# A change to a kernel

A Trainium2 kernel in Tile for eight cores. Each change is traced through the code before it is run; then its result is given, and at the end why.

## The inputs

From the reference program:

~~~python
kernel_name = 'mk_seq_preln_d1_jaxref_r8_94be7d'
_drawn_inputs = setup_float32
def setup_float32(seed: int=0):
    np.random.seed(seed)
    _w = jnp.asarray
    def _L0_attn_setup():
        import jax, jax.numpy as jnp
        import numpy as np
        D_MODEL = 128
        NUM_HEADS = 16
        DEPTH = D_MODEL // NUM_HEADS
        def _split_heads(t, B, S):
            return t.reshape(B, S, NUM_HEADS, DEPTH).transpose(0, 2, 1, 3)
        key = jax.random.key(0)
        ks = jax.random.split(key, 5)
        B, S = (2, 256)
        scale = 1.0 / np.sqrt(D_MODEL)
        return {'x': jax.random.normal(ks[0], (B, S, D_MODEL), dtype=jnp.float32), 'wq': jax.random.normal(ks[1], (D_MODEL, D_MODEL), dtype=jnp.float32) * scale, 'wk': jax.random.normal(ks[2], (D_MODEL, D_MODEL), dtype=jnp.float32) * scale, 'wv': jax.random.normal(ks[3], (D_MODEL, D_MODEL), dtype=jnp.float32) * scale, 'wo': jax.random.normal(ks[4], (D_MODEL, D_MODEL), dtype=jnp.float32) * scale, 'bo': jnp.zeros((D_MODEL,), dtype=jnp.float32)}
    _L0_attn_in = _L0_attn_setup()
    def _L0_ffn_setup():
        import jax, jax.numpy as jnp
        import numpy as np
        TOP_K = 2
        def _mlp(x, w_fc, w_proj):
            return jnp.square(jax.nn.relu(x @ w_fc.T)) @ w_proj.T
        key = jax.random.key(0)
        ks = jax.random.split(key, 6)
        B, S, D, E = (4, 256, 128, 8)
        d_ff = 4 * D
        x = jax.random.normal(ks[0], (B, S, D), dtype=jnp.float32)
        router_w = jax.random.normal(ks[1], (E, D), dtype=jnp.float32) * 0.02
        w_fc = jax.random.normal(ks[2], (E, d_ff, D), dtype=jnp.float32) * 0.02
        w_proj = jax.random.normal(ks[3], (E, D, d_ff), dtype=jnp.float32) * 0.02
        shared_fc = jax.random.normal(ks[4], (d_ff, D), dtype=jnp.float32) * 0.02
        shared_proj = jax.random.normal(ks[5], (D, d_ff), dtype=jnp.float32) * 0.02
        return {'x': x, 'router_w': router_w, 'w_fc': w_fc, 'w_proj': w_proj, 'shared_fc': shared_fc, 'shared_proj': shared_proj}
    _L0_ffn_in = _L0_ffn_setup()
    _d = {'L0_attn_x': _L0_attn_in['x'], 'L0_attn_wq': _L0_attn_in['wq'], 'L0_attn_wk': _L0_attn_in['wk'], 'L0_attn_wv': _L0_attn_in['wv'], 'L0_attn_wo': _L0_attn_in['wo'], 'L0_attn_bo': _L0_attn_in['bo'], 'L0_ffn_router_w': _L0_ffn_in['router_w'], 'L0_ffn_w_fc': _L0_ffn_in['w_fc'], 'L0_ffn_w_proj': _L0_ffn_in['w_proj'], 'L0_ffn_shared_fc': _L0_ffn_in['shared_fc'], 'L0_ffn_shared_proj': _L0_ffn_in['shared_proj']}
    _x0 = _d['L0_attn_x']
    _d['L0_attn_x'] = jax.random.normal(jax.random.fold_in(jax.random.key(0), 1), (32, 256, 128), dtype=_x0.dtype)
    del _x0
    return _d
def setup_float32(seed=0):
    import zlib
    import numpy as np
    out = dict(_drawn_inputs(seed))
    spreads = {'L0_attn_bo': (0.0, 0.1)}
    factors = {'L0_ffn_router_w': 3.234, 'L0_ffn_w_fc': 3.116, 'L0_ffn_w_proj': 2.854}
    for name, (base, spread) in spreads.items():
        noise = np.random.default_rng([zlib.crc32(name.encode()), seed]).standard_normal(out[name].shape)
        drawn = base * np.exp(spread * noise) if base else spread * noise
        out[name] = jnp.asarray(drawn.astype(out[name].dtype))
    for name, factor in factors.items():
        out[name] = (out[name] * factor).astype(out[name].dtype)
    return out
def setup_inputs():
    return {k: jnp.asarray(v).astype(jnp.bfloat16) for k, v in setup_float32(0).items()}
~~~

## The kernel

This version passes the check below.

~~~python
from concourse import bass, mybir
from concourse.libnrt import PhysicalAddress, get_dma_mask_from_physical, logical_to_physical_core_id
from concourse.masks import make_identity
BF = mybir.dt.bfloat16
F32 = mybir.dt.float32
ACTF = mybir.ActivationFunctionType
ALU = mybir.AluOpType
AX = mybir.AxisListType
NB = 4
D = 128
E = 8
SCALE = 1.0 / (8.0 ** 0.5)
def input_shard_spec():
    cores = ("core_a", "core_b", "hbm")
    return {
        "L0_attn_x": (cores, None, None),
        "L0_ffn_w_fc": (cores, None, None),
        "L0_ffn_w_proj": (cores, None, None),
    }
def _rank0_sends(tc, cc, dst, src, sem):
    for arm in tc.SwitchCoreId([mybir.EngineType.Pool], n=128):
        me = arm.logical % 8
        base = arm.logical - me
        root = _phys(base)
        if me:
            cc.remote_dma(dst[:, me], src, remote_sem=sem, pid=root.pnc, routing_id=root.rid,
                          dma_engine_mask=_mask(arm.logical, base))
        else:
            total = sum(bin(_mask(base + r, base)).count("1") for r in range(1, 8))
            cc.wait_entry_barrier(synchronizes=[dst[:]])
            cc.wait_inc(sem, total, acquire=[dst[:]])
def _phys(logical):
    return PhysicalAddress.from_phys(logical_to_physical_core_id(logical))
def _mask(src, dst):
    return get_dma_mask_from_physical(logical_to_physical_core_id(src), logical_to_physical_core_id(dst))
def kernel(tc, ins, outs):
    nc = tc.nc
    x, out = ins["L0_attn_x"], outs[0]
    with (
        tc.sbuf_pool(name="const", bufs=1) as cp,
        tc.sbuf_pool(name="work", bufs=2) as wp,
        tc.sbuf_pool(name="hid", bufs=4) as hp,
        tc.psum_pool(name="big", bufs=3) as pb,
        tc.psum_pool(name="acc", bufs=1) as pa,
        tc.tile_pool(name="dram", bufs=2, space=bass.MemoryType.DRAM) as dp,
    ):
        nc.scalar.preload_act_table_set("natural_log_exp_and_others")
        x_sb = cp.tile([128, NB, 2, D], BF, name="x_sb")
        wts = {}
        for n in ("wq", "wk", "wv", "wo"):
            wts[n] = cp.tile([D, D], BF, name=n)
        bo_b = cp.tile([128, D], BF, name="bo_b")
        rw = cp.tile([E, D], BF, name="rw")
        fc_nat = cp.tile([128, 2, 4, D], BF, name="fc_nat")
        pj_nat = cp.tile([128, 2, 512], BF, name="pj_nat")
        def ldw(eng, n):
            eng.dma_start(out=wts[n][:], in_=ins["L0_attn_" + n][:, :])
        nc.sync.dma_start(out=x_sb[:, 0], in_=x[0].rearrange("(p t) d -> p t d", t=2))
        ldw(nc.scalar, "wk")
        ldw(nc.sync, "wq")
        ldw(nc.scalar, "wv")
        ident = cp.tile([128, 128], BF, name="ident")
        make_identity(nc, ident[:])
        for b in range(1, NB):
            nc.sync.dma_start(out=x_sb[:, b], in_=x[b].rearrange("(p t) d -> p t d", t=2))
        nc.scalar.dma_start(out=fc_nat[:, 0], in_=ins["L0_ffn_w_fc"][0].rearrange("(p c) d -> p c d", c=4))
        nc.scalar.dma_start(out=pj_nat[:, 0], in_=ins["L0_ffn_w_proj"][0])
        nc.sync.dma_start(out=bo_b[:], in_=ins["L0_attn_bo"][None, :].to_broadcast([128, D]))
        ldw(nc.sync, "wo")
        nc.sync.dma_start(out=rw[:], in_=ins["L0_ffn_router_w"][:, :])
        nc.sync.dma_start(out=fc_nat[:, 1], in_=ins["L0_ffn_shared_fc"].rearrange("(p c) d -> p c d", c=4))
        nc.sync.dma_start(out=pj_nat[:, 1], in_=ins["L0_ffn_shared_proj"][:, :])
        eps = cp.tile([128, 1], F32, name="eps")
        nc.gpsimd.memset(eps[:], 1e-5)
        wqp = cp.tile([128, 2, 2, 128], BF, name="wqp")
        wkp = cp.tile([128, 2, 128], BF, name="wkp")
        nc.gpsimd.memset(wqp[:], 0.0)
        nc.gpsimd.memset(wkp[:], 0.0)
        wq4 = wts["wq"][:].rearrange("p (T g j d) -> p T g j d", T=2, g=4, j=2)
        wk4 = wts["wk"][:].rearrange("p (T gj d) -> p T gj d", T=2, d=8)
        wqp4 = wqp[:].rearrange("p T j (g jj d) -> p T j g jj d", g=4, jj=2)
        for j in range(2):
            nc.vector.tensor_copy(out=wqp4[:, :, j, :, j, 0:8], in_=wq4[:, :, :, j, :])
        nc.vector.tensor_copy(out=wkp[:].rearrange("p T (gj d) -> p T gj d", d=16)[:, :, :, 0:8], in_=wk4)
        kbi = cp.tile([128, 1], F32, name="kbi")
        nc.vector.reduce_sum(out=kbi[:], in_=ident[:].rearrange("p (a c) -> p a c", c=16)[:, :, 8], axis=AX.X)
        vm = cp.tile([128, NB, 2, 16, 32], BF, name="vm")
        nc.gpsimd.memset(vm[:], 0.0)
        onesm = cp.tile([128, 16, 32], BF, name="onesm")
        nc.gpsimd.memset(onesm[:], 0.0)
        for j in range(4):
            nc.gpsimd.memset(onesm[:].rearrange("p (g j) c -> p g j c", j=4)[:, :, j, 8 * j:8 * j + 8], 1.0)
        xb = cp.tile([128, NB, 2, D], F32, name="xb")
        rwT = cp.tile([D, E], BF, name="rwT")
        xnT = cp.tile([128, NB, 2, 128], BF, name="xnT")
        kT = cp.tile([128, 2, NB * 256], BF, name="kT")
        qT = cp.tile([128, 2, 2, NB * 256], BF, name="qT")
        wmine = cp.tile([128, 2, 1024], BF, name="wmine")
        wall = cp.tile([128, 8, 1024], BF, name="wall")
        def fcT(e, c):
            return (wmine[:, 1] if e == E else wall[:, e])[:, c * 128:(c + 1) * 128]
        def pjT(e, c):
            return (wmine[:, 1] if e == E else wall[:, e])[:, 512 + c * 128:512 + (c + 1) * 128]
        every = [cp.tile([128, 8, 2 * D], BF, name=f"every{b}") for b in range(NB)]
        def layernorm(src, dst, nt, tag):
            st = wp.tile([128, nt, 6], F32, tag=tag + "st", name="st")
            mv = wp.tile([128, nt, 2], F32, tag=tag + "mv", name="mv")
            for t in range(nt):
                nc.vector.bn_stats(out=st[:, t], in_=src[:, t])
                nc.vector.bn_aggr(out=mv[:, t], in_=st[:, t])
            rs = wp.tile([128, nt], F32, tag=tag + "rs", name="rs")
            nc.scalar.activation(out=rs[:], in_=mv[:, :, 1], func=ACTF.Ln, bias=eps[:])
            nc.scalar.activation(out=rs[:], in_=rs[:], func=ACTF.Exp, scale=-0.5)
            for t in range(nt):
                nc.vector.tensor_scalar(out=dst[:, t], in0=src[:, t], scalar1=mv[:, t, 0:1], scalar2=rs[:, t:t + 1],
                                        op0=ALU.subtract, op1=ALU.mult)
        xns = {}
        bank = [0]
        def bank_tile(name):
            bank[0] ^= 1
            return pa.tile([128, 512], F32, tag=("yp", "m")[bank[0]], name=name)
        def pro_ln(b):
            xns[b] = wp.tile([128, 2, D], BF, tag="xn", name="xn", bufs=4)
            layernorm(x_sb[:, b], xns[b], 2, "l1")
        def pro_t(b):
            pp = bank_tile("pp")
            tpv = pp[:].bitcast(BF)
            for t in range(2):
                nc.tensor.transpose(tpv[:, t * 128:(t + 1) * 128], xns[b][:, t], ident[:])
            nc.vector.tensor_copy(out=xnT[:, b].rearrange("p t n -> p (t n)"), in_=tpv[:, 0:256])
        def pro_k(b):
            xT = xnT[:, b].rearrange("p t n -> p (t n)")
            kp = bank_tile("kp")[:].rearrange("p (T n) -> p T n", T=2)
            for T in range(2):
                nc.tensor.matmul(kp[:, T], lhsT=wkp[:, T], rhs=xT, start=True, stop=True)
            nc.vector.tensor_scalar(out=kT[:, :, 256 * b:256 * b + 256], in0=kp, scalar1=kbi[:], scalar2=None, op0=ALU.add)
        def pro_q(b, T):
            xT = xnT[:, b].rearrange("p t n -> p (t n)")
            act = nc.scalar.copy if b == 0 else nc.vector.tensor_copy
            qp = bank_tile("qp")[:].rearrange("p (j n) -> p j n", j=2)
            for j in range(2):
                nc.tensor.matmul(qp[:, j], lhsT=wqp[:, T, j], rhs=xT, start=True, stop=True)
            act(out=qT[:, T, :, 256 * b:256 * b + 256], in_=qp)
        def pro_v(b):
            xT = xnT[:, b].rearrange("p t n -> p (t n)")
            vp = bank_tile("vp")
            for t in range(2):
                nc.tensor.matmul(vp[:, t * 128:(t + 1) * 128], lhsT=xT[:, t * 128:(t + 1) * 128], rhs=wts["wv"][:], start=True, stop=True)
            for t in range(2):
                vsrc = vp[:, t * 128:(t + 1) * 128].rearrange("p (g j d) -> p g j d", g=4, j=4)
                vd = vm[:, b, t]
                vd = bass.AP(tensor=vd.tensor, offset=vd.offset, ap=[vd.ap[0], [128, 4], [40, 4], [1, 8]])
                nc.vector.tensor_copy(out=vd, in_=vsrc)
        def weights(e):
            pv = pj_nat[:, e].rearrange("p (f c) -> p c f", c=4)
            for half in range(2):
                tpv = bank_tile("tpw")[:].bitcast(BF)
                for c in range(4):
                    nc.tensor.transpose(tpv[:, c * 128:(c + 1) * 128], pv[:, c] if half else fc_nat[:, e, c], ident[:])
                nc.vector.tensor_copy(out=wmine[:, e, half * 512:half * 512 + 512], in_=tpv[:, 0:512])
        def router_w():
            rpv = bank_tile("rps")[:].bitcast(BF)
            nc.tensor.transpose(rpv[:, 0:E], rw[:], ident[0:E, 0:E])
            nc.vector.tensor_copy(out=rwT[:], in_=rpv[:, 0:E])
        P_tiles = {}
        def att_scores(b, i):
            T, kt = i // 2, i % 2
            if i == 0:
                P_tiles[b] = wp.tile([128, 2, 16, 256], BF, tag="P", name="P")
            sps = [pb.tile([128, 2, 2, 256], F32, tag="big", name="sp") for _ in range(2)]
            for gg in range(2):
                for gp in range(2):
                    g = 2 * gp + gg
                    r = slice(32 * g, 32 * g + 32)
                    nc.tensor.matmul(sps[gp][:, gg], lhsT=kT[r, T, b * 256 + kt * 128:b * 256 + kt * 128 + 128],
                                     rhs=qT[r, T, :, b * 256:(b + 1) * 256], start=True, stop=True, tile_position=(32 * g, 0))
            for gp in range(2):
                h0 = 8 * T + 4 * gp
                nc.scalar.activation(out=P_tiles[b][:, kt, h0:h0 + 4].rearrange("p h q -> p (h q)"),
                                     in_=sps[gp][:].rearrange("p g j q -> p (g j q)"), func=ACTF.Exp, scale=SCALE)
        x1s = {}
        def att_out(b):
            P = P_tiles[b]
            nd = pa.tile([128, 2, 256], F32, tag="m", name="nd")
            for w in range(2):
                for j in range(4):
                    for kt in range(2):
                        for g in range(4):
                            h = 4 * g + j
                            lhs = vm[:, b, kt, h] if w == 0 else onesm[:, h]
                            nc.tensor.matmul(nd[32 * g:32 * g + 32, w], lhsT=lhs, rhs=P[:, kt, h],
                                             start=(j == 0 and kt == 0), stop=(j == 3 and kt == 1),
                                             tile_position=(0, 32 * g), skip_group_check=True)
            rec = wp.tile([128, 256], F32, tag="rec", name="rec")
            nc.scalar.activation(out=rec[:], in_=nd[:, 1], func=ACTF.Ln)
            nc.scalar.activation(out=rec[:], in_=rec[:], func=ACTF.Exp, scale=-1.0)
            cT = wp.tile([128, 256], BF, tag="cT", name="cT")
            nc.vector.tensor_mul(out=cT[:], in0=nd[:, 0], in1=rec[:])
            op = pa.tile([128, 512], F32, tag="m", name="op")
            for t in range(2):
                nc.tensor.matmul(op[:, t * 128:(t + 1) * 128], lhsT=cT[:, t * 128:(t + 1) * 128], rhs=wts["wo"][:], start=True, stop=True)
            x1 = wp.tile([128, 2, D], F32, tag="x1", name="x1", bufs=3)
            nc.vector.tensor_add(out=x1[:], in0=op[:, 0:256].rearrange("p (t d) -> p t d", t=2), in1=xb[:, b])
            x1s[b] = x1
        ffn_in = {}
        x2s = {}
        def ffn_prep(b):
            x1 = x1s[b]
            xn = wp.tile([128, 2, D], BF, tag="xn2", name="xn2")
            layernorm(x1, xn, 2, "l2")
            tp = pa.tile([128, 512], F32, tag="m", name="tp2")
            tpv = tp[:].bitcast(BF)
            for t in range(2):
                nc.tensor.transpose(tpv[:, t * 128:(t + 1) * 128], xn[:, t], ident[:])
            x2T = wp.tile([128, 2, 128], BF, tag="x2T", name="x2T")
            nc.vector.tensor_copy(out=x2T[:], in_=tpv[:, 0:256].rearrange("p (t n) -> p t n", t=2))
            lp = pa.tile([128, 512], F32, tag="m", name="lp")
            lg = lp[:, 0:16].rearrange("p (t e) -> p t e", t=2)
            for t in range(2):
                nc.tensor.matmul(lg[:, t], lhsT=x2T[:, t], rhs=rwT[:], start=True, stop=True)
            m8 = wp.tile([128, 2, E], F32, tag="m8", name="m8")
            for t in range(2):
                nc.vector.max(out=m8[:, t], in_=lg[:, t])
            dl = wp.tile([128, 2, E], F32, tag="dl", name="dl")
            nc.vector.tensor_sub(out=dl[:], in0=lg, in1=m8[:, :, 0:1].to_broadcast([128, 2, E]))
            mk = wp.tile([128, 2, E], F32, tag="mk", name="mk")
            nc.vector.tensor_tensor(out=mk[:], in0=lg, in1=m8[:, :, 1:2].to_broadcast([128, 2, E]), op=ALU.is_ge)
            ex = wp.tile([128, 2, 2, E], F32, tag="ex", name="ex")
            nc.scalar.activation(out=ex[:, 0], in_=dl[:], func=ACTF.Exp)
            nc.vector.tensor_mul(out=ex[:, 1], in0=mk[:], in1=ex[:, 0])
            zs = wp.tile([128, 2, 2], F32, tag="zs", name="zs")
            nc.vector.reduce_sum(out=zs[:], in_=ex[:], axis=AX.X)
            dn = wp.tile([128, 2], F32, tag="dn", name="dn")
            nc.vector.scalar_tensor_tensor(out=dn[:], in0=zs[:, 0], scalar=1e-9, in1=zs[:, 1], op0=ALU.mult, op1=ALU.max)
            nc.scalar.activation(out=dn[:], in_=dn[:], func=ACTF.Ln)
            nc.vector.tensor_sub(out=dl[:], in0=dl[:], in1=dn[:].unsqueeze(2).to_broadcast([128, 2, E]))
            nc.scalar.activation(out=dl[:], in_=dl[:], func=ACTF.Exp, scale=0.5)
            sq = wp.tile([128, 2, E], BF, tag="sq", name="sq")
            nc.vector.tensor_mul(out=sq[:], in0=dl[:], in1=mk[:])
            sp = pa.tile([128, 512], F32, tag="m", name="sqp")
            spv = sp[:].bitcast(BF)
            nc.tensor.transpose(spv[0:16, 0:128], sq[:].rearrange("p t e -> p (t e)"), ident[:])
            sqT = wp.tile([16, 128], BF, tag="sqT", name="sqT")
            nc.vector.tensor_copy(out=sqT[:], in_=spv[0:16, 0:128])
            sqd = dp.tile([16, 128], BF, tag="sqd", name="sqd")
            nc.sync.dma_start(out=sqd[:], in_=sqT[:])
            bc = wp.tile([128, 2, E, 128], BF, tag="bc", name="bc")
            nc.sync.dma_start(out=bc[:].rearrange("p t e n -> p (t e n)"),
                              in_=sqd[:].rearrange("r n -> (r n)").unsqueeze(0).to_broadcast([128, 2048]))
            xsT = wp.tile([128, 2, E + 1, 128], BF, tag="xsT", name="xsT")
            for t in range(2):
                nc.vector.tensor_mul(out=xsT[:, t, 0:E], in0=x2T[:, t:t + 1].to_broadcast([128, E, 128]), in1=bc[:, t])
            x2s[b] = x2T
            yp = pa.tile([128, 2, D], F32, tag="yp", name="yp")
            ffn_in[b] = (xsT, yp)
        def ffn_expert(b, i, e):
            xsT, yp = ffn_in[b]
            hps = pb.tile([128, 4, 256], F32, tag="big", name="hps")
            for c in range(4):
                nc.tensor.matmul(hps[:, c], lhsT=fcT(e, c), rhs=(x2s[b][:] if e == E else xsT[:, :, e]), start=True, stop=True)
            hr = hp.tile([128, 4, 256], BF, tag="hr", name="hr")
            hs = hp.tile([128, 4, 256], BF, tag="hs", name="hs")
            if i % 3 != 1:
                nc.scalar.activation(out=hr[:], in_=hps[:], func=ACTF.Relu)
            else:
                nc.vector.tensor_scalar_max(out=hr[:], in0=hps[:], scalar1=0.0)
            if i % 3 == 1:
                nc.gpsimd.tensor_mul(out=hs[:], in0=hr[:], in1=hr[:])
            else:
                nc.vector.tensor_mul(out=hs[:], in0=hr[:], in1=hr[:])
            hss[b, i] = hs
        hss = {}
        def ffn_y(b, i, e):
            yp = ffn_in[b][1]
            hs = hss[b, i]
            for c in range(4):
                for t in range(2):
                    nc.tensor.matmul(yp[:, t], lhsT=hs[:, c, t * 128:(t + 1) * 128], rhs=pjT(e, c),
                                     start=(i == 0 and c == 0 and t == 0), stop=(i == E and c == 3),
                                     skip_group_check=True)
        yo = cp.tile([128, NB, 2, D], BF, name="yo")
        def ffn_out(b):
            xsT, yp = ffn_in[b]
            nc.vector.tensor_add(out=yo[:, b], in0=yp[:], in1=x1s[b][:])
        order = [E] + list(range(E))
        def sends(b):
            _rank0_sends(tc, cc, every[b], yo[:, b].rearrange("p t d -> p (t d)"), cc.sems[b])
            nc.vector.tensor_copy(out=every[b][:, 0], in_=yo[:, b].rearrange("p t d -> p (t d)"))
            ov = out[:, :, :].rearrange("(r b) (p t) d -> b p r (t d)", r=8, t=2)
            (nc.sync if b % 2 else nc.scalar).dma_start(out=ov[b], in_=every[b][:])
        warm = cp.tile([128, 512], BF, name="warm")
        nc.vector.memset(warm[:], 0.0)
        wps = pa.tile([128, 512], F32, tag="m", name="wps")
        for _ in range(10):
            nc.tensor.matmul(wps[:], lhsT=warm[:, 0:128], rhs=warm[:], start=True, stop=True)
        pro_ln(0)
        pro_t(0)
        pro_k(0)
        pro_q(0, 0)
        pro_q(0, 1)
        def send_weights():
            with tc.collective(replica_groups=[list(range(8))], shared_outs=[wall[:]], sems=1) as cw:
                inc = cw.remote_dma_broadcast_einops(wall[:], wmine[:, 0], remote_sem=cw.sems[0], repeat="R p f -> S p R f")
                cw.wait_inc(cw.sems[0], inc, acquire=[wall[:]])
        def early(b):
            for t in range(2):
                nc.gpsimd.tensor_add(out=xb[:, b, t], in0=x_sb[:, b, t], in1=bo_b[:])
        for i in range(2):
            att_scores(0, i)
        for b in range(1, NB):
            pro_ln(b)
            pro_t(b)
            pro_k(b)
            pro_q(b, 0)
            pro_q(b, 1)
            if b < 3:
                att_scores(0, b + 1)
            if b == 1:
                pro_v(0)
                weights(0)
                send_weights()
                router_w()
        for b in range(1, NB):
            pro_v(b)
        weights(1)
        for b in range(NB):
            early(b)
        for b in range(NB):
            nc.gpsimd.memset(every[b][:], 0.0)
        ev = []
        for b in range(NB):
            ev.append((4 * (b + 1) - 0.5, "B", b, 0))
            for i in range(4):
                if b:
                    ev.append((4 * b + i, "A", b, i))
            for i in range(9):
                p = 10 + (9 * b + i) / 3
                ev.append((p, "C", b, i))
                ev.append((p + 0.7, "Y", b, i))
            ev.append((p + 0.8, "O", b, 0))
        ev.sort()
        with tc.collective(replica_groups=[list(range(8))], shared_outs=[every[b][:] for b in range(NB)], sems=NB) as cc:
            for _, k, b, i in ev:
                if k == "A":
                    att_scores(b, i)
                elif k == "B":
                    att_out(b)
                    ffn_prep(b)
                elif k == "C":
                    ffn_expert(b, i, order[i])
                elif k == "Y":
                    ffn_y(b, i, order[i])
                elif k == "O":
                    ffn_out(b)
                    sends(b)
~~~

## The check

Each version is built for the chip and then run in the instruction-level simulator with its race detector on. The run must end, and the outputs must be finite and agree with the reference within bounds. A version can fail by a data race, a semaphore race, a deadlock, NaN or inf, wrong values, a read of memory that it has not written, or a refusal by the build. The simulator fills memory that was never written with NaN and refuses most reads of bytes that still belong to an earlier tile. Tile gives a tile its slot at its first write; tiles of one tag take their slots in the order in which the code first writes them, while other ready work may be reordered; a deadlock over slots is found when the kernel is built.

## Change 1, to the kernel above

~~~diff
--- before.py
+++ after.py
@@ -79,11 +79,12 @@
         wq4 = wts["wq"][:].rearrange("p (T g j d) -> p T g j d", T=2, g=4, j=2)
         wk4 = wts["wk"][:].rearrange("p (T gj d) -> p T gj d", T=2, d=8)
         wqp4 = wqp[:].rearrange("p T j (g jj d) -> p T j g jj d", g=4, jj=2)
-        for j in range(2):
-            nc.vector.tensor_copy(out=wqp4[:, :, j, :, j, 0:8], in_=wq4[:, :, :, j, :])
-        nc.vector.tensor_copy(out=wkp[:].rearrange("p T (gj d) -> p T gj d", d=16)[:, :, :, 0:8], in_=wk4)
         kbi = cp.tile([128, 1], F32, name="kbi")
-        nc.vector.reduce_sum(out=kbi[:], in_=ident[:].rearrange("p (a c) -> p a c", c=16)[:, :, 8], axis=AX.X)
+        def consts():
+            for j in range(2):
+                nc.vector.tensor_copy(out=wqp4[:, :, j, :, j, 0:8], in_=wq4[:, :, :, j, :])
+            nc.vector.tensor_copy(out=wkp[:].rearrange("p T (gj d) -> p T gj d", d=16)[:, :, :, 0:8], in_=wk4)
+            nc.vector.reduce_sum(out=kbi[:], in_=ident[:].rearrange("p (a c) -> p a c", c=16)[:, :, 8], axis=AX.X)
         vm = cp.tile([128, NB, 2, 16, 32], BF, name="vm")
         nc.gpsimd.memset(vm[:], 0.0)
         onesm = cp.tile([128, 16, 32], BF, name="onesm")
@@ -122,25 +123,28 @@
         def pro_ln(b):
             xns[b] = wp.tile([128, 2, D], BF, tag="xn", name="xn", bufs=4)
             layernorm(x_sb[:, b], xns[b], 2, "l1")
-        def pro_t(b):
+        def pro_t(b0, n):
             pp = bank_tile("pp")
             tpv = pp[:].bitcast(BF)
-            for t in range(2):
-                nc.tensor.transpose(tpv[:, t * 128:(t + 1) * 128], xns[b][:, t], ident[:])
-            nc.vector.tensor_copy(out=xnT[:, b].rearrange("p t n -> p (t n)"), in_=tpv[:, 0:256])
+            for b in range(b0, b0 + n):
+                for t in range(2):
+                    c = 2 * (b - b0) + t
+                    nc.tensor.transpose(tpv[:, c * 128:(c + 1) * 128], xns[b][:, t], ident[:])
+            nc.vector.tensor_copy(out=xnT[:, b0:b0 + n].rearrange("p b t n -> p (b t n)"), in_=tpv[:, 0:256 * n])
         def pro_k(b):
             xT = xnT[:, b].rearrange("p t n -> p (t n)")
             kp = bank_tile("kp")[:].rearrange("p (T n) -> p T n", T=2)
             for T in range(2):
                 nc.tensor.matmul(kp[:, T], lhsT=wkp[:, T], rhs=xT, start=True, stop=True)
             nc.vector.tensor_scalar(out=kT[:, :, 256 * b:256 * b + 256], in0=kp, scalar1=kbi[:], scalar2=None, op0=ALU.add)
-        def pro_q(b, T):
+        def pro_q(b):
             xT = xnT[:, b].rearrange("p t n -> p (t n)")
-            act = nc.scalar.copy if b == 0 else nc.vector.tensor_copy
-            qp = bank_tile("qp")[:].rearrange("p (j n) -> p j n", j=2)
-            for j in range(2):
-                nc.tensor.matmul(qp[:, j], lhsT=wqp[:, T, j], rhs=xT, start=True, stop=True)
-            act(out=qT[:, T, :, 256 * b:256 * b + 256], in_=qp)
+            qp = pb.tile([128, 2, 2, 256], F32, tag="big", name="qp")
+            for T in range(2):
+                for j in range(2):
+                    nc.tensor.matmul(qp[:, T, j], lhsT=wqp[:, T, j], rhs=xT, start=True, stop=True)
+                act = nc.vector.tensor_copy if (T and b) else nc.scalar.copy
+                act(out=qT[:, T, :, 256 * b:256 * b + 256], in_=qp[:, T])
         def pro_v(b):
             xT = xnT[:, b].rearrange("p t n -> p (t n)")
             vp = bank_tile("vp")
@@ -166,7 +170,7 @@
         def att_scores(b, i):
             T, kt = i // 2, i % 2
             if i == 0:
-                P_tiles[b] = wp.tile([128, 2, 16, 256], BF, tag="P", name="P")
+                P_tiles[b] = wp.tile([128, 2, 16, 256], BF, tag="P", name="P", bufs=3)
             sps = [pb.tile([128, 2, 2, 256], F32, tag="big", name="sp") for _ in range(2)]
             for gg in range(2):
                 for gp in range(2):
@@ -181,7 +185,8 @@
         x1s = {}
         def att_out(b):
             P = P_tiles[b]
-            nd = pa.tile([128, 2, 256], F32, tag="m", name="nd")
+            bt = "yp" if b == 0 else "m"
+            nd = pa.tile([128, 2, 256], F32, tag=bt, name="nd")
             for w in range(2):
                 for j in range(4):
                     for kt in range(2):
@@ -196,7 +201,7 @@
             nc.scalar.activation(out=rec[:], in_=rec[:], func=ACTF.Exp, scale=-1.0)
             cT = wp.tile([128, 256], BF, tag="cT", name="cT")
             nc.vector.tensor_mul(out=cT[:], in0=nd[:, 0], in1=rec[:])
-            op = pa.tile([128, 512], F32, tag="m", name="op")
+            op = pa.tile([128, 512], F32, tag=bt, name="op")
             for t in range(2):
                 nc.tensor.matmul(op[:, t * 128:(t + 1) * 128], lhsT=cT[:, t * 128:(t + 1) * 128], rhs=wts["wo"][:], start=True, stop=True)
             x1 = wp.tile([128, 2, D], F32, tag="x1", name="x1", bufs=3)
@@ -205,16 +210,17 @@
         ffn_in = {}
         x2s = {}
         def ffn_prep(b):
+            bt = "yp" if b == 0 else "m"
             x1 = x1s[b]
             xn = wp.tile([128, 2, D], BF, tag="xn2", name="xn2")
             layernorm(x1, xn, 2, "l2")
-            tp = pa.tile([128, 512], F32, tag="m", name="tp2")
+            tp = pa.tile([128, 512], F32, tag=bt, name="tp2")
             tpv = tp[:].bitcast(BF)
             for t in range(2):
                 nc.tensor.transpose(tpv[:, t * 128:(t + 1) * 128], xn[:, t], ident[:])
             x2T = wp.tile([128, 2, 128], BF, tag="x2T", name="x2T")
             nc.vector.tensor_copy(out=x2T[:], in_=tpv[:, 0:256].rearrange("p (t n) -> p t n", t=2))
-            lp = pa.tile([128, 512], F32, tag="m", name="lp")
+            lp = pa.tile([128, 512], F32, tag=bt, name="lp")
             lg = lp[:, 0:16].rearrange("p (t e) -> p t e", t=2)
             for t in range(2):
                 nc.tensor.matmul(lg[:, t], lhsT=x2T[:, t], rhs=rwT[:], start=True, stop=True)
@@ -237,7 +243,7 @@
             nc.scalar.activation(out=dl[:], in_=dl[:], func=ACTF.Exp, scale=0.5)
             sq = wp.tile([128, 2, E], BF, tag="sq", name="sq")
             nc.vector.tensor_mul(out=sq[:], in0=dl[:], in1=mk[:])
-            sp = pa.tile([128, 512], F32, tag="m", name="sqp")
+            sp = pa.tile([128, 512], F32, tag=bt, name="sqp")
             spv = sp[:].bitcast(BF)
             nc.tensor.transpose(spv[0:16, 0:128], sq[:].rearrange("p t e -> p (t e)"), ident[:])
             sqT = wp.tile([16, 128], BF, tag="sqT", name="sqT")
@@ -293,11 +299,6 @@
         wps = pa.tile([128, 512], F32, tag="m", name="wps")
         for _ in range(10):
             nc.tensor.matmul(wps[:], lhsT=warm[:, 0:128], rhs=warm[:], start=True, stop=True)
-        pro_ln(0)
-        pro_t(0)
-        pro_k(0)
-        pro_q(0, 0)
-        pro_q(0, 1)
         def send_weights():
             with tc.collective(replica_groups=[list(range(8))], shared_outs=[wall[:]], sems=1) as cw:
                 inc = cw.remote_dma_broadcast_einops(wall[:], wmine[:, 0], remote_sem=cw.sems[0], repeat="R p f -> S p R f")
@@ -305,23 +306,35 @@
         def early(b):
             for t in range(2):
                 nc.gpsimd.tensor_add(out=xb[:, b, t], in0=x_sb[:, b, t], in1=bo_b[:])
-        for i in range(2):
-            att_scores(0, i)
-        for b in range(1, NB):
-            pro_ln(b)
-            pro_t(b)
-            pro_k(b)
-            pro_q(b, 0)
-            pro_q(b, 1)
-            if b < 3:
-                att_scores(0, b + 1)
-            if b == 1:
-                pro_v(0)
-                weights(0)
-                send_weights()
-                router_w()
-        for b in range(1, NB):
-            pro_v(b)
+        with tc.manual_schedule(engines={mybir.EngineType.DVE}):
+            pro_ln(0)
+            consts()
+            pro_t(0, 1)
+            pro_k(0)
+            pro_q(0)
+            att_scores(0, 0)
+            pro_ln(1)
+        pro_ln(2)
+        pro_ln(3)
+        att_scores(0, 1)
+        pro_t(1, 3)
+        pro_v(0)
+        pro_k(1)
+        pro_q(1)
+        att_scores(0, 2)
+        att_scores(0, 3)
+        att_out(0)
+        ffn_prep(0)
+        weights(0)
+        send_weights()
+        router_w()
+        pro_k(2)
+        pro_q(2)
+        pro_v(1)
+        pro_k(3)
+        pro_q(3)
+        pro_v(2)
+        pro_v(3)
         weights(1)
         for b in range(NB):
             early(b)
@@ -329,7 +342,8 @@
             nc.gpsimd.memset(every[b][:], 0.0)
         ev = []
         for b in range(NB):
-            ev.append((4 * (b + 1) - 0.5, "B", b, 0))
+            if b:
+                ev.append((4 * (b + 1) - 0.5, "B", b, 0))
             for i in range(4):
                 if b:
                     ev.append((4 * b + i, "A", b, i))
~~~

### Trace

1. The hunks in order.
- Hunk 1: the copies into `wqp` and `wkp` and the `kbi` reduce move into `consts()`.
- Hunk 2: `pro_t(b0, n)` packs up to three batches into one bank tile. `pro_q(b)` uses a "big" PSUM tile in place of two bank tiles.
- Hunk 3: tag "P" goes to `bufs=3`.
- Hunks 4 to 7: `nd`, `op`, `tp2`, `lp` and `sqp` take tag "yp" when b is 0.
- Hunks 8 and 9: the prologue is reordered. A `manual_schedule` block on DVE wraps its start, and `att_out(0)` and `ffn_prep(0)` are called before `weights(0)`, `send_weights()`, `router_w()` and `early(b)`.
- Hunk 10: event "B" is dropped for b = 0.

2. `consts()`. The definitions of `wq4`, `wk4`, `wqp4` and `kbi` stay ahead of the function. It is called after `pro_ln(0)` and before `pro_k(0)`, the first reader of `wkp` and `kbi`, and before `pro_q(0)`, the first reader of `wqp`. The gpsimd memsets of `wqp` and `wkp` are still traced earlier. The writers precede the readers.

3. `pro_t`. With b0=1, n=3, c runs 0 to 5, so the transposes fill bf16 columns 0 to 767, which is 1536 bytes of a 2048-byte bank. The copy reads `tpv[:, 0:768]` into `xnT[:, 1:4]`, which is 3·2·128 = 768 elements. The shapes agree. Each transpose writes 128 even, aligned columns, so the pairing of 2-byte slots that the Trainium skill (PSUM) describes lands each element at its own address. `xns[1]`, `xns[2]` and `xns[3]` are written by `pro_ln` calls traced before; tag "xn" has four slots for four tiles.

4. `pro_q`. The tile is [128, 2, 2, 256] fp32, 4096 bytes, two banks. `qp[:, T]` is 512 fp32, exactly one bank, and each matmul writes 256 columns of it. The second matmul of a T has `start=True` and clears bits only, over that bank; nothing accumulates there, so the data of the first stays. The "big" tag holds 3 × 2 banks and pool "acc" holds two, eight in all. Fits.

5. Space. P is 2·16·256·2 = 16384 bytes, so the third slot adds 16 KiB. Constants come to about 75 KiB (`wall` and `every` 16 KiB each, `vm`, `qT` 8 KiB each, the rest small), work to about 48 KiB of P plus some 25 KiB, hidden to 16 KiB. Roughly 165 KiB against about 208 usable: a wide margin.

6. Could the "yp" chain for b = 0 deadlock? The order of first writes is `nd`, `op`, `tp2`, `lp`, `sqp`, and each is consumed before the next one's data exists: `rec` and `cT` read `nd`, `x1` reads `op`, `x2T` reads `tp2`, and `sq` depends on the reads of `lp`. The final `yp` of `ffn_prep(0)` is only declared there; its first write is in `ffn_y(0, 0, E)`, inside the collective. Bank tiles tagged "yp" from `weights(0)` and later calls are written in between, and the slot is given at first write. No cycle appears.

7. The manual block. DVE order is `pro_ln(0)`, `consts`, the `pro_t` copy, the `kT` add, then `pro_ln(1)`. `pro_q(0)` uses `nc.scalar.copy` for both T, and the score activations are on ScalarE. Each DVE entry depends on earlier DVE entries, or on TensorE, ScalarE, GpSimd and DMA work that needs no later DVE entry. `layernorm` needs `eps`, set by a memset traced before. No circular wait.

8. Operands of the moved `att_out(0)`. `P_tiles[0]` is complete: `att_scores(0, 0..3)` precede it. `vm[:, 0]` is written by `pro_v(0)`, also before. `onesm` and `wts["wo"]` come from earlier memsets and a DMA. The last instruction is `nc.vector.tensor_add(out=x1[:], in0=op[...], in1=xb[:, b])`. Who writes `xb[:, 0]`? The only writer is `early`: `nc.gpsimd.tensor_add(out=xb[:, b, t], in0=x_sb[:, b, t], in1=bo_b[:])`. Its loop, `for b in range(NB): early(b)`, stays after `weights(1)`. In code order the new sequence is `att_scores(0, 3)`, `att_out(0)`, `ffn_prep(0)`, `weights(0)`, ..., `weights(1)`, `early(0)`. In the old code event "B" of b = 0 ran inside the collective, after that loop. So at the add, not one byte of `xb` has been written by anything traced before.

9. Could Tile's dependency tracking still put `early(0)` first? Dependencies come from the tile's access history in trace order. At the add the history of `xb` holds no writer, so no read-after-write edge is made; the later write of `xb[:, 0]` becomes a write after a read and is held behind the add. The order is thus fixed the wrong way round. Moreover `xb` has no slot, since a slot comes at the first write. This does not close: it is a read of a tile never written.

10. `ffn_prep(0)` has the same pattern. `nc.tensor.matmul(lg[:, t], lhsT=x2T[:, t], rhs=rwT[:], ...)` reads `rwT`, whose only writer is the copy `nc.vector.tensor_copy(out=rwT[:], in_=rpv[:, 0:E])` in `router_w()`. That call is traced after `ffn_prep(0)`, behind `send_weights()`. This too is a read before any write, met later than that of `xb`.

11. Remaining places. `wall` and `wmine` are first read by `ffn_expert` in the collective, after both `weights` calls and `send_weights()`. The events still run "B" for b = 1 to 3, and `ffn_in[0]`, `x2s[0]` and `x1s[0]` are set before the "C" events of b = 0. Tag "x1" has three slots, as before. Nothing there fails.

12. Weighing. Layout, banks, space and slot order hold. The unwritten `xb[:, 0]` read is certain on every schedule, with `rwT` second. NaN in the result would only be the downstream effect if the read were let through, and a build-time complaint would have the same cause. The forecast is a refused read of never-written memory, first at `xb` in `att_out(0)`.

Verdict before the run: it reads memory that it has not written, or goes out of bounds (chance of passing: 3 in 100).

### Result

The version read memory that it had not written, or went out of bounds.

~~~text
concourse.bass_interp.WorkerFailure: Worker process crashed during simulation: 1 (exit code 1), 2 (exit code 1), 3 (exit code 1), 4 (exit code 1), 5 (exit code 1), 6 (exit code 1), 7 (exit code 1), 8 (exit code 1)
Worker 1 raised RuntimeError: Attempt to read data for sbuf tensor xb_155 (id: 22) accessed memory that's uninitialized
(The other workers' errors are in this exception's `raised`, and on stderr.)
~~~

## Trying a fix

Step 8 found this fault: `xb_155` in the message is `xb`, read by the add in `att_out(0)` before `early(0)`. Step 10's `rwT` is the same slip. A repair must trace `early(0)` and `router_w()` ahead of their readers, keeping the early attention output.

~~~diff
--- before.py
+++ after.py
@@ -324,9 +324,10 @@
         att_scores(0, 2)
         att_scores(0, 3)
+        router_w()
+        early(0)
         att_out(0)
         ffn_prep(0)
         weights(0)
         send_weights()
-        router_w()
         pro_k(2)
         pro_q(2)
@@ -337,5 +338,5 @@
         pro_v(3)
         weights(1)
-        for b in range(NB):
+        for b in range(1, NB):
             early(b)
         for b in range(NB):
~~~

`xb[:, 0]` and `rwT` gain their writers in trace order before the add and the router matmul, so both reads wait for written data. The router's bank tile now takes tag "yp" just before `nd`; its copy frees the slot with no need of later work. Later bank tiles keep alternating, and no space is added. A fault hidden so far, in the manual block or in the slots, is the remaining risk, and looks small. Chance of passing: 88 in 100.

The patched version passed the check.

The run shows that with the patch both reads find written memory, though it was not run on a chip. No run tested the `router_w()` move alone. `early(0)` and `router_w()` are now traced before `att_out(0)`, which gives up that part of the new order. By the code, `router_w()` could also stand directly before `ffn_prep(0)`, where its result is first read; that place was not run. The early attention output, the manual block and the packed transposes stay.

## Why change 1 failed

The check fails a version that reads memory it has not written. Tile makes a read wait only for writers traced before it, so the add, traced before `early(0)`, waited for no write of `xb[:, 0]`. Before the change, event "B" ran `att_out(0)` and `ffn_prep(0)` inside the collective, after `router_w()` and the `early` loop.

On a chip (not run) the code settles it as harm: the add would take whatever lay in `xb`'s bytes, and the residual and output would be wrong.

The trace in hindsight. The forecast was right, and step 8 decided it. Three statements are false. Step 5's "some 25 KiB" of work besides P is about 28.5 KiB: `xsT` 9216 bytes, `bc` 8192, `x1` 3072 and the rest; the total is near 168 KiB, so its finding holds. Step 9's "`xb` has no slot" is false: the message names a built SBUF tensor that the simulator read as uninitialized. Step 11's "`wall` and `wmine` are first read by `ffn_expert`" is false for `wmine`: `remote_dma_broadcast_einops` in `send_weights()` reads `wmine[:, 0]` first, after `weights(0)`. No run showed `rwT` as a second fault; the code alone settles it, and the patched version lacks it. Change 1 was built and reached the simulator, and a deadlock over slots is found at the build, so step 6's doubt is settled by its own run. The patched version, with the same manual block, passed, which settles step 7's.

To carry over. When a call is moved earlier in a Tile kernel, list each buffer it and its callees read and find the line that writes those bytes ahead of the new place, including small helpers left behind such as `early` and `router_w`.
